# A change to a kernel

A Trainium2 kernel in raw Bass. Each change is traced through the code before it is run; then its result is given, and at the end why.

## The inputs

From the reference program:

~~~python
kernel_name = 'mk_gnn_preln_d1_gnn_r8_fece94'
_drawn_inputs = setup_inputs
def setup_inputs(seed: int=0):
    np.random.seed(seed)
    _w = jnp.asarray
    def _rec_inputs():
        import jax
        import jax.numpy as jnp
        _gk = jax.random.key(seed)
        x = -6.415e-05 + 1 * jax.random.normal(jax.random.fold_in(_gk, 1), (1250, 1024), jnp.float32)
        _s = jax.random.randint(jax.random.fold_in(_gk, 2), (20000,), 0, 1250, jnp.int32)
        _d = jax.random.randint(jax.random.fold_in(_gk, 3), (20000,), 0, 1250, jnp.int32)
        _loop = jnp.arange(1250, dtype=jnp.int32)
        src = jnp.concatenate([_s, _d, _loop])
        dst = jnp.concatenate([_d, _s, _loop])
        _o = jnp.argsort(dst, stable=True)
        src = src[_o]
        dst = dst[_o]
        return (x, src, dst)
    x, src, dst = _rec_inputs()
    def _L0_gnn_setup():
        import jax, jax.numpy as jnp
        import numpy as np
        N_NODES = 1250
        N_EDGES = 10000
        D = 1024
        def _sage_sum(h, src, dst, Ws, Wn, b):
            h_neigh = jax.ops.segment_sum(h[src], dst, num_segments=N_NODES)
            return h @ Ws + h_neigh @ Wn + b
        key = jax.random.key(seed)
        ks = jax.random.split(key, 8)
        s = 1.0 / np.sqrt(D)
        x = jax.random.normal(ks[0], (N_NODES, D), dtype=jnp.float32)
        edge_index = jax.random.randint(ks[1], (2, N_EDGES), 0, N_NODES, dtype=jnp.int32)
        Ws1 = jax.random.normal(ks[2], (D, D), dtype=jnp.float32) * s
        Wn1 = jax.random.normal(ks[3], (D, D), dtype=jnp.float32) * s
        b1 = jnp.zeros((D,), dtype=jnp.float32)
        Ws2 = jax.random.normal(ks[4], (D, D), dtype=jnp.float32) * s
        Wn2 = jax.random.normal(ks[5], (D, D), dtype=jnp.float32) * s
        b2 = jnp.zeros((D,), dtype=jnp.float32)
        return {'x': x, 'edge_index': edge_index, 'Ws1': Ws1, 'Wn1': Wn1, 'b1': b1, 'Ws2': Ws2, 'Wn2': Wn2, 'b2': b2}
    _L0_gnn_all = _L0_gnn_setup()
    _L0_gnn_in = {k: v for k, v in _L0_gnn_all.items() if k in ('Ws1', 'Wn1', 'b1', 'Ws2', 'Wn2', 'b2')}
    del _L0_gnn_all
    return {'x': x, 'src': src, 'dst': dst, 'L0_gnn_Ws1': _L0_gnn_in['Ws1'], 'L0_gnn_Wn1': _L0_gnn_in['Wn1'], 'L0_gnn_b1': _L0_gnn_in['b1'], 'L0_gnn_Ws2': _L0_gnn_in['Ws2'], 'L0_gnn_Wn2': _L0_gnn_in['Wn2'], 'L0_gnn_b2': _L0_gnn_in['b2']}
def setup_inputs(seed=0):
    import zlib
    import numpy as np
    out = dict(_drawn_inputs(seed))
    spreads = {'L0_gnn_b1': (0.0, 0.8), 'L0_gnn_b2': (0.0, 0.8)}
    factors = {}
    for name, (base, spread) in spreads.items():
        noise = np.random.default_rng([zlib.crc32(name.encode()), seed]).standard_normal(out[name].shape)
        drawn = base * np.exp(spread * noise) if base else spread * noise
        out[name] = jnp.asarray(drawn.astype(out[name].dtype))
    for name, factor in factors.items():
        out[name] = (out[name] * factor).astype(out[name].dtype)
    return out
~~~

## The kernel

This version passes the check below. Parts that the changes do not touch are left out, as marked.

~~~python
import concourse.bass as bass
from concourse import mybir
from contextlib import ExitStack
F32 = mybir.dt.float32
F32R = mybir.dt.float32r
F16 = mybir.dt.float16
I32 = mybir.dt.int32
ALU = mybir.AluOpType
ACT = mybir.ActivationFunctionType
P = 128
N = 1250
D = 1024
E = 41250
KF = D // P
NT = -(-N // P)
LAST = N - (NT - 1) * P
NPAD = NT * P
HALF = D // 2
HI, LO = 0, 1
PRODUCTS = ((HI, HI), (HI, LO), (LO, HI))
CH = ((0, 416), (416, 416), (832, 418))
WIN = 16
NW = NPAD // WIN
WPT = P // WIN
ROW = 5
ROWX = 16
EROWS = E // ROW
SAMPLE = 3
EP = 125
EPP = E // EP
RPP = EPP // ROW
NSAMP = RPP // SAMPLE
KEY = WIN + 2
ANY = 8
NCOL = NT * WIN
GROUP = 3
NG = -(-NW // GROUP)
HOT = 4
NS = NW // 2
SPW = WPT // 2
SLAB_LAG = 6
EPS = 1e-5
EARLY = 8
LEAD, SPAN = 0, 80
LO_LAG = 8
HOT_AHEAD = 3
def up(size):
    return -(-size // 32) * 32
def rows_of(t):
    return LAST if t == NT - 1 else P
def group_of(w):
    return w // GROUP
# ... lines 53 to 76 left out
def sync_order():
    ends = y1_ends()
    yield ("windows", EARLY - 1)
    for p, event in enumerate(stage1_order()):
        if event[:2] == ("y1", NT - 1):
            yield ("slab", event[2])
            if event[2] == 2:
                yield ("windows", EARLY)
        if event == ("y1", 2 * NT - 1, 6):
            yield ("w_st", 0)
        if p in ends:
            yield ("y1", ends[p])
            if ends[p] == NT - 1:
                yield ("windows", EARLY + 1)
# ... lines 91 to 108 left out
def gnn_kernel(nc, x, src, dst, ws1, wn1, b1, ws2, wn2, b2, out):
    edge_rows = nc.dram_tensor("edge_rows", (EROWS + P + 3, ROWX), F16, kind="Internal").ap()
    y1_dram = nc.dram_tensor("y1_dram", (N, D), F32, kind="Internal").ap()
    ctx = ExitStack()
    with ctx:
        base = up(nc.sbuf_base)
        def at(name, shape, dt, offset):
            return nc.alloc_sbuf_tensor_at(name, shape, dt, offset=base + offset)
        def sem(name):
            return ctx.enter_context(nc.semaphore(name))
        AT0 = 2 * KF * NPAD * 4
        R0 = AT0 + NT * NPAD * 4
        W0 = R0 + 2 * HALF * 4 * NT
        HT = at("HT", [P, 2, KF, NPAD], F32R, 0)
        AT = at("AT", [P, NT, NPAD], F32R, AT0)
        xin = at("xin", [P, NT, D], F32, AT0)
        hbuf = at("hbuf", [P, 2, D], F32, AT0 + NT * D * 4)
        W = at("W", [P, KF, 2, HALF], F32R, W0)
# ... lines 127 to 130 left out
        HOT_END = o
# ... lines 132 to 157 left out
        C0 = o
        h1T = at("h1T", [P, KF, N], F32, R0)
        ST0 = W0 + 5 * 2 * HALF * 4
# ... lines 161 to 164 left out
        y2 = at("y2", [P, NT, 2, HALF], F32R, R0)
        x_out = at("x_out", [P, 2, HALF], F32, W0 + KF * 2 * HALF * 4)
        b2_sb = at("b2_sb", [P, HALF], F32, W0 + KF * 2 * HALF * 4 + 2 * HALF * 4)
        o = max(C0, ST0 + 2 * D * 4 + 2 * NPAD * 4)
        b1_sb = at("b1_sb", [P, KF], F32, o); o += up(KF * 4)
# ... lines 170 to 176 left out
        unused = at("unused", [P, 8], F32, o); o += 32
# ... lines 178 to 181 left out
        PS = ctx.enter_context(nc.psum_tensor("PS", [P, 8, 512], F32))
        PSF = PS[:, :, :].rearrange("p b n -> p (b n)")
# ... lines 184 to 200 left out
        h1_done = sem("h1_done"); h1_freed = sem("h1_freed"); h1_hi = sem("h1_hi"); h1_lo = sem("h1_lo")
        tile_done = sem("tile_done"); y2_hi = sem("y2_hi"); tile_freed = sem("tile_freed")
        x2_in = [sem(f"x2_in_{i}") for i in range(2)]; x2_biased = sem("x2_biased")
        out_saved = [sem(f"out_saved_{i}") for i in range(2)]
        RING34 = (6, 7, 0, 1)
        BR1, Y1_BANKS = 6, 2
        COUNT_BANKS = (4, 5)
        ACH = ((0, 4), (4, 4), (8, 2))
        CHBANK = ((0, 1, 2), (3, 4, 5))
        block = ctx.enter_context(nc.Block())
        @block.sync
        def _(sp):
            def slab_used(use, k):
                if k == KF - 1 and use == 0:
                    sp.wait_ge(y1_done, NT)
                elif k == KF - 1 and use % 2 == 0:
                    sp.wait_ge(tile_done, use // 2 * 2 * NT - NT)
                else:
                    sp.wait_ge(w_used, sum((KF - 1, KF - 1, KF - 1, KF, KF - 1, KF)[:use]) + k + 1)
            def load_w(m, half, k):
                sp.dma_start(W_raw[:, k, LO, :],
                             m[k * P:(k + 1) * P, half * HALF:(half + 1) * HALF]).then_inc(w_raw[k], 16)
            def load_x_tile(t):
                r = rows_of(t)
# ... lines 225 to 264 left out
            for what, n in sync_order():
                if what == "slab":
                    slab_used(0, n)
                    load_w(wn1, 1, n)
                elif what == "w_st":
                    sp.wait_ge(w_used, KF - 1 + 2)
                    load_w_st(0)
                elif what == "windows":
# ... lines 273 to 294 left out
            sp.wait_ge(h1_done, KF - 1)
            for k in range(KF):
                if k == 5:
                    sp.wait_ge(wst_used, KF)
                if k == 7:
                    sp.wait_ge(h1_done, KF)
                load_w(wn2, 0, k)
            def load_x(t, half, r, n):
                if n >= 2:
                    sp.wait_ge(out_saved[n % 2], 16 * (n // 2))
                sp.dma_start(x_out[:r, n % 2, :],
                             x[t * P:t * P + r, half * HALF:(half + 1) * HALF]).then_inc(x2_in[n % 2], 16)
            for half in range(2):
                if half:
                    sp.wait_ge(x2_biased, NT)
                else:
                    sp.wait_ge(h1_done, KF)
                sp.dma_start(b2_sb[:, :], b2[half * HALF:(half + 1) * HALF].partition_broadcast(P)).then_inc(b2_in, 16)
                for k in range(KF):
                    slab_used(2 + 2 * half, k)
                    load_w(ws2, half, k)
                for t in range(NT):
                    n = half * NT + t
                    load_x(t, half, rows_of(t), n)
                    if t == NT - 1 and half == 0:
                        for k in range(KF):
                            slab_used(3, k)
                            load_w(wn2, 1, k)
                    if t:
                        r = rows_of(t - 1)
                        sp.wait_ge(tile_freed, 4 + 2 * NT * half + NT + t)
                        sp.dma_start(out[(t - 1) * P:(t - 1) * P + r, half * HALF:(half + 1) * HALF],
                                     x_out[:r, (n - 1) % 2, :]).then_inc(out_saved[(n - 1) % 2], 16)
                sp.wait_ge(tile_freed, 4 + 2 * NT * (half + 1))
                sp.dma_start(out[(NT - 1) * P:N, half * HALF:(half + 1) * HALF],
                             x_out[:LAST, (NT - 1) % 2, :]).then_inc(out_saved[(NT - 1) % 2], 16)
            for i in range(2):
                sp.wait_ge(out_saved[i], NT * 16)
        @block.gpsimd
        def _(pool):
            nc.gpsimd.memset(unused[:, 5:6], 0.0).then_inc(warm, 1)
            nc.gpsimd.memset(minus_half[:, :], -0.5).then_inc(pool_self, 1)
            nc.gpsimd.memset(pad_row[:, :], -1.0).then_inc(setup, 1)
            nc.gpsimd.memset(edge_f16[:, :, 3 * ROW:ROWX], 0.0).then_inc(setup, 1)
            nc.gpsimd.iota(win_start[:, :], pattern=[[WIN, NW]], base=0, channel_multiplier=0,
                           allow_small_or_imprecise_dtypes=True).then_inc(setup, 1)
            nc.gpsimd.memset(unused[:, 0:1], 0.0).then_inc(hot_free, 2 * HOT)
            nc.gpsimd.memset(unused[:, 2:3], 0.0).then_inc(y1_freed, Y1_BANKS)
            nc.gpsimd.memset(unused[:, 3:4], 0.0).then_inc(h1_freed, 3 + 1)
            nc.gpsimd.memset(unused[:, 4:5], 0.0).then_inc(tile_freed, 4)
            nc.gpsimd.memset(ident[:, :], 0.0).then_inc(pool_self, 1)
            pool.wait_ge(pool_self, 2)
            nc.gpsimd.affine_select(out=ident[:, :], in_=ident[:, :], compare_op=ALU.not_equal, fill=1.0,
                                    base=0, pattern=[[-1, P]], channel_multiplier=1).then_inc(setup, 1)
            nc.gpsimd.memset(ones_f16[:, :], 1.0).then_inc(setup, 1)
            nc.gpsimd.memset(ones[:, :], 1.0).then_inc(setup, 1)
            def w_low(n, k):
                pool.wait_ge(w_hi, n + 1)
                nc.gpsimd.tensor_tensor(W[:, k, LO, :], W_raw[:, k, LO, :], W[:, k, HI, :].bitcast(F32),
                                        ALU.subtract).then_inc(w_lo, 1)
# ... lines 355 to 379 left out
            for a in range(NT):
# ... lines 381 to 383 left out
                def in_pairs(field):
                    return rows[:, :, field * ROW:(field + 1) * ROW].rearrange("p (u e) i -> p u e i", e=2)
                def pairs(tile):
                    return tile[:, a * SPW:(a + 1) * SPW, :, :].rearrange("p u i e -> p u e i")
# ... lines 388 to 390 left out
                pool.wait_ge(clipped, 2 * a + 1)
                nc.gpsimd.tensor_scalar(place, place, -1.0, float(WIN), ALU.max, ALU.min).then_inc(clipped, 1)
                pool.wait_ge(clipped, 2 * a + 2)
                nc.gpsimd.tensor_tensor(pairs(pair_key), in_pairs(1), in_pairs(2), ALU.add).then_inc(rebased, 1)
            for half in range(2):
                pool.wait_ge(b2_in, 16 * (half + 1))
                for t in range(NT):
                    i, r = half * NT + t, rows_of(t)
                    pool.wait_ge(x2_in[i % 2], 16 * (i // 2 + 1))
                    nc.gpsimd.tensor_tensor(x_out[:r, i % 2, :], x_out[:r, i % 2, :], b2_sb[:r, :],
                                            ALU.add).then_inc(x2_biased, 1)
        @block.scalar
        def _(act):
            def w_high(n, k):
                act.wait_ge(w_raw[k], 16 * (n // KF + 1))
                nc.scalar.activation(W[:, k, HI, :], W_raw[:, k, LO, :], ACT.Copy).then_inc(w_hi, 1)
# ... lines 407 to 473 left out
            def stationary_high(j):
                w_st_high(j)
                y_st_high(j)
# ... lines 477 to 480 left out
            def h1_save(j, parity):
                act.wait_ge(h1_done, j + 1)
                for c, (o_, w_) in enumerate(CH):
                    nc.scalar.activation(h1T[:, bass.ds(j, 1), o_:o_ + w_], PS[:, CHBANK[parity][c], 0:w_].unsqueeze(1),
                                         ACT.Identity, bias=b1_sb[:, bass.ds(j, 1)]).then_inc(h1_freed, 1)
# ... lines 486 to 493 left out
            for k in range(5):
                w_high(2 * KF + k, k)
            act.wait_ge(wst_used, KF)
            act.wait_ge(h1_freed, 1 + 3 * KF)
            for k in range(KF - 1):
                nc.scalar.activation(HT[:, HI, k, 0:N], h1T[:, k, :], ACT.Copy).then_inc(h1_hi, 1)
            for k in (5, 6):
                w_high(2 * KF + k, k)
            act.wait_ge(h1_done, KF)
            for c, (o_, w_) in enumerate(CH):
                nc.scalar.activation(HT[:, HI, KF - 1, o_:o_ + w_], PS[:, CHBANK[1][c], 0:w_],
                                     ACT.Identity, bias=b1_sb[:, KF - 1:KF]).then_inc(h1_hi, 1)
            w_high(3 * KF - 1, KF - 1)
            n = 3 * KF
            for half in range(2):
                for t in range(NT):
                    if t == NT - 1:
                        for k in range(KF):
                            w_high(n, k)
                            n += 1
                    r, i = rows_of(t), 2 * NT * half + t
                    act.wait_ge(tile_done, i + 1)
                    nc.scalar.activation(y2[:r, t, HI, :], PS[:r, RING34[i % 4], :], ACT.Copy).then_inc(y2_hi, 1)
                if half == 0:
                    for k in range(KF):
                        w_high(n, k)
                        n += 1
        @block.vector
        def _(dve):
# ... lines 523 to 594 left out
            def w_low(n, k):
                dve.wait_ge(w_hi, n + 1)
                nc.vector.tensor_tensor(W[:, k, LO, :], W_raw[:, k, LO, :], W[:, k, HI, :].bitcast(F32),
                                        ALU.subtract).then_inc(w_lo, 1)
# ... lines 599 to 636 left out
            with dve.Fori(0, KF) as j:
# ... lines 638 to 643 left out
                nc.vector.tensor_tensor(y_st[:LAST, LO, NT - 1, :], y_st_raw[:LAST, LO, NT - 1, :],
                                        y_st[:LAST, HI, NT - 1, :].bitcast(F32), ALU.subtract).then_inc(yst_lo, 1)
            for k in range(5):
                w_low(2 * KF + k, k)
            for k in range(KF - 1):
                dve.wait_ge(h1_hi, k + 1)
                nc.vector.tensor_tensor(HT[:, LO, k, 0:N], h1T[:, k, :], HT[:, HI, k, 0:N].bitcast(F32),
                                        ALU.subtract).then_inc(h1_lo, 1)
            for k in (5, 6):
                w_low(2 * KF + k, k)
            for c, (o_, w_) in enumerate(CH):
                dve.wait_ge(h1_hi, KF + c)
                nc.vector.scalar_tensor_tensor(HT[:, LO, KF - 1, o_:o_ + w_], PS[:, CHBANK[1][c], 0:w_],
                                               b1_sb[:, KF - 1:KF], HT[:, HI, KF - 1, o_:o_ + w_].bitcast(F32),
                                               ALU.add, ALU.subtract).then_inc(h1_lo, 1)
            w_low(3 * KF - 1, KF - 1)
            for half in range(2):
                for t in range(NT):
                    r, n = rows_of(t), 2 * NT * half + t
                    if t == NT - 1:
                        for k in range(KF):
                            w_low((3 + 2 * half) * KF + k, k)
                    dve.wait_ge(y2_hi, NT * half + t + 1)
                    nc.vector.tensor_tensor(y2[:r, t, LO, :], PS[:r, RING34[n % 4], :], y2[:r, t, HI, :].bitcast(F32),
                                            ALU.subtract).then_inc(tile_freed, 1)
                for t in range(NT):
                    r, n = rows_of(t), 2 * NT * half + NT + t
                    if t == NT - 1 and half == 0:
                        for k in range(KF):
                            w_low(4 * KF + k, k)
                    dve.wait_ge(x2_biased, NT * half + t + 1)
                    dve.wait_ge(tile_done, n + 1)
                    i = (NT * half + t) % 2
                    nc.vector.tensor_tensor(x_out[:r, i, :], PS[:r, RING34[n % 4], :], x_out[:r, i, :],
                                            ALU.add).then_inc(tile_freed, 1)
        @block.tensor
        def _(pe):
            def count_window(w):
                g, col, (u, e) = group_of(w), w % GROUP * NCOL, divmod(w, 2)
                pe.wait_ge(hot_ready, u + 1)
                if w % GROUP == 0 and g >= 2:
                    pe.wait_ge(counts_saved, g - 1)
                for i in range(ROW):
                    ins = nc.tensor.matmul(PS[:, COUNT_BANKS[g % 2], col:col + NCOL], hot_m[:, u % HOT, i, :, e],
                                           hot_n[:, u % HOT, i, :, e], start=i == 0, stop=i == ROW - 1)
                ins.then_inc(hot_free, 1)
            def slab_products(bank, t, k, first, last):
                r = rows_of(t)
                for m, (a, b) in enumerate(PRODUCTS):
                    ins = nc.tensor.matmul(PS[:r, bank, :], HT[:, a, k, t * P:t * P + r], W[:, k, b, :],
                                           start=first and m == 0, stop=last and m == 2)
                return ins
# ... lines 696 to 763 left out
            def feature_tile(j, parity, dt):
# ... lines 765 to 774 left out
                for s in range(NT):
                    r = rows_of(s)
                    for part in (HI, LO):
                        for c, (o_, w_) in enumerate(CH):
                            ins = nc.tensor.matmul(PS[:, banks[c], 0:w_], y_st[:r, part, s, :].bitcast(dt),
                                                   AT[:r, s, o_:o_ + w_].bitcast(dt),
                                                   start=False, stop=s == NT - 1 and part == LO)
                ins.then_inc(h1_done, 1)
            def layer_two(half, dt):
                for t in range(NT):
                    pe.wait_ge(tile_freed, half * (2 * NT) + (t + 1))
                    if t in (0, 3, 6):
                        pe.wait_ge(h1_lo, KF + t // 3)
                    for k in range(KF):
                        if t == 0:
                            pe.wait_ge(w_lo, half * (2 * KF) + (2 * KF + k + 1))
                        ins = slab_products(RING34[t % 4], t, k, k == 0, k == KF - 1)
                        if k == KF - 1:
                            ins.then_inc(tile_done, 1)
                        elif t == NT - 1:
                            ins.then_inc(w_used, 1)
                for t in range(NT):
                    bank = RING34[(NT + t) % 4]
                    pe.wait_ge(tile_freed, half * (2 * NT) + (NT + t + 1))
                    for k in range(KF):
                        if t == 0:
                            pe.wait_ge(w_lo, half * (2 * KF) + (3 * KF + k + 1))
                        ins = slab_products(bank, t, k, k == 0, False)
                        if t == NT - 1:
                            ins.then_inc(w_used, 1)
                    if t == 0:
                        pe.wait_ge(tile_freed, half * (2 * NT) + (4 + NT))
                    for s in range(NT):
                        r = rows_of(s)
                        for part in (HI, LO):
                            ins = nc.tensor.matmul(PS[:rows_of(t), bank, :], AT[:r, s, t * P:t * P + rows_of(t)].bitcast(dt),
                                                   y2[:r, s, part, :].bitcast(dt),
                                                   start=False, stop=s == NT - 1 and part == LO)
                    ins.then_inc(tile_done, 1)
            for want, dt in ((0, F32R), (1, F32)):
                with pe.If(redo == want):
# ... lines 816 to 818 left out
                    with pe.Fori(0, 2) as half:
                        layer_two(half, dt)
def kernel(x, src, dst, L0_gnn_Ws1, L0_gnn_Wn1, L0_gnn_b1, L0_gnn_Ws2, L0_gnn_Wn2, L0_gnn_b2):
    import numpy as np
    import concourse.bacc as bacc
    from concourse.bass_utils import run_bass_kernel_spmd
    nc = bacc.Bacc("TRN2", target_bir_lowering=False, num_devices=1, dynamic_dma_scratch_size=1024)
    arrays, args = {}, []
    for name, a in (("x", x), ("src", src), ("dst", dst), ("ws1", L0_gnn_Ws1), ("wn1", L0_gnn_Wn1), ("b1", L0_gnn_b1),
                    ("ws2", L0_gnn_Ws2), ("wn2", L0_gnn_Wn2), ("b2", L0_gnn_b2)):
        a = np.ascontiguousarray(a)
        arrays[name + "_in"] = a
        args.append(nc.dram_tensor(name + "_in", a.shape, mybir.dt.from_np(a.dtype), kind="ExternalInput").ap())
    args.append(nc.dram_tensor("out_0", (N, D), F32, kind="ExternalOutput").ap())
    gnn_kernel(nc, *args)
    r = run_bass_kernel_spmd(nc, [arrays], core_ids=[0])
    return r.results[0]["out_0"]
~~~

## The check

Each version is built for the chip and then run in the instruction-level simulator with its race detector on. The run must end, and the outputs must be finite and agree with the reference within bounds. A version can fail by a data race, a semaphore race, a deadlock, NaN or inf, wrong values, a read of memory that it has not written, or a refusal by the build. The simulator fills memory that was never written with NaN and refuses most reads of bytes that still belong to an earlier tile.

## Change 1, to the kernel above

~~~diff
--- before.py
+++ after.py
@@ -44,6 +44,54 @@
 LEAD, SPAN = 0, 80
 LO_LAG = 8
 HOT_AHEAD = 3
+KB = KF // 2
+MB = NT // 2
+ROWS2 = MB * P
+LEFT = {1: ((0, 0), (1, 1), ALU.add), 2: ((1, 0), (1, 1), ALU.add), 3: ((0, 0),), 4: ((1, 1),),
+        5: ((0, 0), (0, 1), ALU.add), 6: ((1, 0), (0, 0), ALU.subtract), 7: ((0, 1), (1, 1), ALU.subtract)}
+RIGHT = {1: ((0, 0), (1, 1), ALU.add), 2: ((0, 0),), 3: ((0, 1), (1, 1), ALU.subtract), 4: ((1, 0), (0, 0), ALU.subtract),
+         5: ((1, 1),), 6: ((0, 0), (0, 1), ALU.add), 7: ((1, 0), (1, 1), ALU.add)}
+TARGETS = {1: ((0, 0, ALU.add), (1, 1, ALU.add)), 2: ((1, 0, ALU.add), (1, 1, ALU.subtract)),
+           3: ((0, 1, ALU.add), (1, 1, ALU.add)), 4: ((0, 0, ALU.add), (1, 0, ALU.add)),
+           5: ((0, 0, ALU.subtract), (0, 1, ALU.add)), 6: ((1, 1, ALU.add),), 7: ((0, 0, ALU.add),)}
+SEQUENCE = (("s", 3), ("s", 6), ("y", 7), ("s", 7), ("y", 4), ("s", 4), ("y", 1), ("s", 1), ("y", 5), ("s", 5),
+            ("y", 2), ("s", 2), ("y", 3), ("y", 6))
+STEPS = len(SEQUENCE) * KB
+PARTIALS = len(SEQUENCE) * MB
+BANKS2 = (6, 7, 0, 1, 2, 3, 4, 5)
+RAW_SLOTS = 3
+EARLY_RAW = KB
+def new_left(p):
+    return p == 0 or SEQUENCE[p - 1][1] != SEQUENCE[p][1]
+def left_number(p, k):
+    return sum(new_left(q) for q in range(p)) * KB - (not new_left(p)) * KB + k
+def left_is_sum(p):
+    return len(LEFT[SEQUENCE[p][1]]) == 3
+def right_is_sum(p):
+    return len(RIGHT[SEQUENCE[p][1]]) == 3
+def left_sums(p):
+    return sum(KB for q in range(p + 1) if new_left(q) and left_is_sum(q))
+def right_sums(n):
+    return sum(right_is_sum(q // KB) for q in range(n))
+def right_copies(n):
+    return sum(not right_is_sum(q // KB) for q in range(n % KB, n + 1, KB))
+def evictions():
+    seen = set()
+    for p, (what, m) in enumerate(SEQUENCE):
+        blocks = [(what, row, col) for row, col, _ in TARGETS[m]]
+        for i in range(MB):
+            for row, col, op in TARGETS[m]:
+                yield p, i, row, col, op, "ACT" if what == "y" and (what, row, col) not in seen else "DVE"
+        seen.update(blocks)
+def evicted(engine, g):
+    return sum(e[5] == engine and e[0] * MB + e[1] <= g for e in evictions())
+def writes_of(what, row, col, i):
+    seen, found = {"ACT": 0, "DVE": 0}, []
+    for p, j, r, c, _, engine in evictions():
+        seen[engine] += 1
+        if (SEQUENCE[p][0], r, c, j) == (what, row, col, i):
+            found.append((p, engine, seen[engine]))
+    return found
 def up(size):
     return -(-size // 32) * 32
 def rows_of(t):
@@ -156,16 +204,27 @@
         o = W0 + KF * 2 * HALF * 4
         y1_out = at("y1_out", [P, 2, HALF], F32, o); o += up(2 * HALF * 4)
         C0 = o
-        h1T = at("h1T", [P, KF, N], F32, R0)
+        h1T = at("h1T", [P, KF, NPAD], F32, R0)
         ST0 = W0 + 5 * 2 * HALF * 4
         W_st = at("W_st", [P, 2, KF, P], F32R, ST0)
         W_st_raw = at("W_st_raw", [P, 2, KF, P], F32, ST0)
         y_st = at("y_st", [P, 2, NT, P], F32R, ST0 + 2 * D * 4)
         y_st_raw = at("y_st_raw", [P, 2, NT, P], F32, ST0 + 2 * D * 4)
-        y2 = at("y2", [P, NT, 2, HALF], F32R, R0)
-        x_out = at("x_out", [P, 2, HALF], F32, W0 + KF * 2 * HALF * 4)
-        b2_sb = at("b2_sb", [P, HALF], F32, W0 + KF * 2 * HALF * 4 + 2 * HALF * 4)
-        o = max(C0, ST0 + 2 * D * 4 + 2 * NPAD * 4)
+        left = at("left", [P, KB, 2, ROWS2], F32R, W0)
+        left_sum = at("left_sum", [P, KB, 2, ROWS2], F32, W0)
+        o = ST0
+        raw = at("raw", [P, RAW_SLOTS, 2, HALF], F32, o); o += RAW_SLOTS * 2 * HALF * 4
+        right = at("right", [P, KB, 2, HALF], F32R, ST0 + 2 * D * 4 + 2 * NPAD * 4 - 2 * HALF * 4)
+        right_sum = at("right_sum", [P, KB, 2, HALF], F32, ST0 + 2 * D * 4 + 2 * NPAD * 4 - 2 * HALF * 4)
+        assert o <= ST0 + 2 * D * 4 + 2 * NPAD * 4 - 2 * HALF * 4
+        o = ST0 + 2 * D * 4 + 2 * NPAD * 4 + (KB - 1) * 2 * HALF * 4
+        s2 = at("s2", [P, NT, D], F32, 0)
+        y2 = at("y2", [P, NT, D], F32, NT * D * 4)
+        y2_low = at("y2_low", [P, NT, D], F32R, NT * D * 4)
+        y2_high = at("y2_high", [P, 2, NT, HALF], F32R, R0)
+        raw_early = at("raw_early", [P, EARLY_RAW, 2, HALF], F32, NT * D * 4)
+        b2_sb = at("b2_sb", [P, 2, 2, HALF], F32, NT * D * 4 + (NT - 2) * D * 4)
+        assert 2 * NT * D <= 2 * KF * NPAD
         b1_sb = at("b1_sb", [P, KF], F32, o); o += up(KF * 4)
         stats = at("stats", [P, 2, 2, 6], F32, o); o += up(2 * 2 * 6 * 4)
         mv = at("mv", [P, 2, 2], F32, o); o += 32
@@ -198,25 +257,37 @@
         g_self = sem("g_self"); g_ready = sem("g_ready"); g_free = sem("g_free"); g_counts = sem("g_counts"); g_saved = sem("g_saved"); g_written = sem("g_written")
         wst_in = sem("wst_in"); wst_hi = sem("wst_hi"); wst_lo = sem("wst_lo"); wst_used = sem("wst_used")
         yst_in = sem("yst_in"); yst_hi = sem("yst_hi"); yst_lo = sem("yst_lo")
-        h1_done = sem("h1_done"); h1_freed = sem("h1_freed"); h1_hi = sem("h1_hi"); h1_lo = sem("h1_lo")
-        tile_done = sem("tile_done"); y2_hi = sem("y2_hi"); tile_freed = sem("tile_freed")
-        x2_in = [sem(f"x2_in_{i}") for i in range(2)]; x2_biased = sem("x2_biased")
-        out_saved = [sem(f"out_saved_{i}") for i in range(2)]
-        RING34 = (6, 7, 0, 1)
+        h1_done = sem("h1_done"); h1_freed = sem("h1_freed"); h1_padded = sem("h1_padded")
+        raw_early_in = [sem(f"raw_early_in_{k}") for k in range(EARLY_RAW)]; raw_in = [sem(f"raw_in_{i}") for i in range(RAW_SLOTS)]
+        right_in = [sem(f"right_in_{k}") for k in range(KB)]
+        left_summed = sem("left_summed"); left_hi = sem("left_hi"); left_lo = sem("left_lo")
+        right_summed = sem("right_summed"); right_hi = sem("right_hi"); right_lo = sem("right_lo")
+        step_done = sem("step_done"); tile_done = sem("tile_done")
+        act_evicted = sem("act_evicted"); dve_evicted = sem("dve_evicted")
+        x2_in = [sem(f"x2_in_{half}") for half in range(2)]; x2_biased = [sem(f"x2_biased_{half}") for half in range(2)]
+        y2_hi = sem("y2_hi"); y2_lo = sem("y2_lo"); out_ready = sem("out_ready"); out_saved = sem("out_saved")
         BR1, Y1_BANKS = 6, 2
         COUNT_BANKS = (4, 5)
         ACH = ((0, 4), (4, 4), (8, 2))
         CHBANK = ((0, 1, 2), (3, 4, 5))
+        def h1_block(row, col, k):
+            return h1T[:, col * KB + k, row * ROWS2:(row + 1) * ROWS2]
+        def result(what, row, col, i):
+            return (s2 if what == "s" else y2)[:, row * MB + i, col * HALF:(col + 1) * HALF]
+        def wait_step(engine, n):
+            p, k = divmod(n, KB)
+            if k == KB - 1:
+                engine.wait_ge(tile_done, (p + 1) * MB)
+            else:
+                engine.wait_ge(step_done, p * (KB - 1) + k + 1)
         block = ctx.enter_context(nc.Block())
         @block.sync
         def _(sp):
-            def slab_used(use, k):
-                if k == KF - 1 and use == 0:
+            def slab_used(k):
+                if k == KF - 1:
                     sp.wait_ge(y1_done, NT)
-                elif k == KF - 1 and use % 2 == 0:
-                    sp.wait_ge(tile_done, use // 2 * 2 * NT - NT)
                 else:
-                    sp.wait_ge(w_used, sum((KF - 1, KF - 1, KF - 1, KF, KF - 1, KF)[:use]) + k + 1)
+                    sp.wait_ge(w_used, k + 1)
             def load_w(m, half, k):
                 sp.dma_start(W_raw[:, k, LO, :],
                              m[k * P:(k + 1) * P, half * HALF:(half + 1) * HALF]).then_inc(w_raw[k], 16)
@@ -264,7 +335,7 @@
                              ws1[:, j * P:(j + 1) * P].rearrange("(k p) c -> p k c", p=P)).then_inc(wst_in, 16)
             for what, n in sync_order():
                 if what == "slab":
-                    slab_used(0, n)
+                    slab_used(n)
                     load_w(wn1, 1, n)
                 elif what == "w_st":
                     sp.wait_ge(w_used, KF - 1 + 2)
@@ -292,44 +363,52 @@
                              y1_dram[0:(NT - 1) * P, j * P:(j + 1) * P].rearrange("(s p) c -> p s c", p=P)).then_inc(yst_in, 16)
                 sp.dma_start(y_st_raw[:LAST, LO, NT - 1, :],
                              y1_dram[(NT - 1) * P:N, j * P:(j + 1) * P]).then_inc(yst_in, 16)
-            sp.wait_ge(h1_done, KF - 1)
-            for k in range(KF):
-                if k == 5:
-                    sp.wait_ge(wst_used, KF)
-                if k == 7:
-                    sp.wait_ge(h1_done, KF)
-                load_w(wn2, 0, k)
-            def load_x(t, half, r, n):
-                if n >= 2:
-                    sp.wait_ge(out_saved[n % 2], 16 * (n // 2))
-                sp.dma_start(x_out[:r, n % 2, :],
-                             x[t * P:t * P + r, half * HALF:(half + 1) * HALF]).then_inc(x2_in[n % 2], 16)
+            def quarter(n, which, to):
+                what, m = SEQUENCE[n // KB]
+                row, col = RIGHT[m][which]
+                return sp.dma_start(to, (ws2 if what == "s" else wn2)[row * HALF + n % KB * P:row * HALF + (n % KB + 1) * P,
+                                                                      col * HALF:(col + 1) * HALF])
+            def load_right(n):
+                if right_is_sum(n // KB):
+                    r = right_sums(n)
+                    if r < EARLY_RAW:
+                        for which in range(2):
+                            quarter(n, which, raw_early[:, r, which, :]).then_inc(raw_early_in[r], 16)
+                    else:
+                        if r >= EARLY_RAW + RAW_SLOTS:
+                            sp.wait_ge(right_summed, r - RAW_SLOTS + 1)
+                        elif r == EARLY_RAW + RAW_SLOTS - 1:
+                            sp.wait_ge(h1_done, KF)
+                        for which in range(2):
+                            quarter(n, which, raw[:, (r - EARLY_RAW) % RAW_SLOTS, which, :]).then_inc(
+                                raw_in[(r - EARLY_RAW) % RAW_SLOTS], 16)
+                else:
+                    wait_step(sp, n - KB)
+                    quarter(n, 0, right_sum[:, n % KB, LO, :]).then_inc(right_in[n % KB], 16)
+            def load_x(half, t):
+                r = rows_of(t)
+                sp.dma_start(s2[:r, t, half * HALF:(half + 1) * HALF],
+                             x[t * P:t * P + r, half * HALF:(half + 1) * HALF]).then_inc(x2_in[half], 16)
+            sp.wait_ge(wst_used, KF)
+            for n in range(EARLY_RAW):
+                load_right(n)
+            for half in (1, 0):
+                sp.dma_start(b2_sb[:, half, 1, :], b2[half * HALF:(half + 1) * HALF].partition_broadcast(P)).then_inc(b2_in, 16)
+            for n in range(EARLY_RAW, EARLY_RAW + RAW_SLOTS - 1):
+                load_right(n)
+            for t in range(NT):
+                load_x(1, t)
+            for n in range(EARLY_RAW + RAW_SLOTS - 1, STEPS):
+                load_right(n)
+                if 2 * KB <= n < 2 * KB + NT:
+                    load_x(0, n - 2 * KB)
             for half in range(2):
-                if half:
-                    sp.wait_ge(x2_biased, NT)
-                else:
-                    sp.wait_ge(h1_done, KF)
-                sp.dma_start(b2_sb[:, :], b2[half * HALF:(half + 1) * HALF].partition_broadcast(P)).then_inc(b2_in, 16)
-                for k in range(KF):
-                    slab_used(2 + 2 * half, k)
-                    load_w(ws2, half, k)
                 for t in range(NT):
-                    n = half * NT + t
-                    load_x(t, half, rows_of(t), n)
-                    if t == NT - 1 and half == 0:
-                        for k in range(KF):
-                            slab_used(3, k)
-                            load_w(wn2, 1, k)
-                    if t:
-                        r = rows_of(t - 1)
-                        sp.wait_ge(tile_freed, 4 + 2 * NT * half + NT + t)
-                        sp.dma_start(out[(t - 1) * P:(t - 1) * P + r, half * HALF:(half + 1) * HALF],
-                                     x_out[:r, (n - 1) % 2, :]).then_inc(out_saved[(n - 1) % 2], 16)
-                sp.wait_ge(tile_freed, 4 + 2 * NT * (half + 1))
-                sp.dma_start(out[(NT - 1) * P:N, half * HALF:(half + 1) * HALF],
-                             x_out[:LAST, (NT - 1) % 2, :]).then_inc(out_saved[(NT - 1) % 2], 16)
-            for i in range(2):
-                sp.wait_ge(out_saved[i], NT * 16)
+                    r = rows_of(t)
+                    sp.wait_ge(out_ready, half * NT + t + 1)
+                    sp.dma_start(out[t * P:t * P + r, half * HALF:(half + 1) * HALF],
+                                 s2[:r, t, half * HALF:(half + 1) * HALF]).then_inc(out_saved, 16)
+            sp.wait_ge(out_saved, 2 * NT * 16)
         @block.gpsimd
         def _(pool):
             nc.gpsimd.memset(unused[:, 5:6], 0.0).then_inc(warm, 1)
@@ -341,7 +420,6 @@
             nc.gpsimd.memset(unused[:, 0:1], 0.0).then_inc(hot_free, 2 * HOT)
             nc.gpsimd.memset(unused[:, 2:3], 0.0).then_inc(y1_freed, Y1_BANKS)
             nc.gpsimd.memset(unused[:, 3:4], 0.0).then_inc(h1_freed, 3 + 1)
-            nc.gpsimd.memset(unused[:, 4:5], 0.0).then_inc(tile_freed, 4)
             nc.gpsimd.memset(ident[:, :], 0.0).then_inc(pool_self, 1)
             pool.wait_ge(pool_self, 2)
             nc.gpsimd.affine_select(out=ident[:, :], in_=ident[:, :], compare_op=ALU.not_equal, fill=1.0,
@@ -392,13 +470,37 @@
                 nc.gpsimd.tensor_scalar(place, place, -1.0, float(WIN), ALU.max, ALU.min).then_inc(clipped, 1)
                 pool.wait_ge(clipped, 2 * a + 2)
                 nc.gpsimd.tensor_tensor(pairs(pair_key), in_pairs(1), in_pairs(2), ALU.add).then_inc(rebased, 1)
-            for half in range(2):
-                pool.wait_ge(b2_in, 16 * (half + 1))
-                for t in range(NT):
-                    i, r = half * NT + t, rows_of(t)
-                    pool.wait_ge(x2_in[i % 2], 16 * (i // 2 + 1))
-                    nc.gpsimd.tensor_tensor(x_out[:r, i % 2, :], x_out[:r, i % 2, :], b2_sb[:r, :],
-                                            ALU.add).then_inc(x2_biased, 1)
+            pool.wait_ge(h1_done, 1)
+            nc.gpsimd.memset(h1T[:, :, N:NPAD], 0.0).then_inc(h1_padded, 1)
+            def add_bias(t):
+                r = rows_of(t)
+                pool.wait_ge(b2_in, 32)
+                pool.wait_ge(x2_in[0], 16 * NT)
+                nc.gpsimd.tensor_tensor(s2[:r, t, 0:HALF], s2[:r, t, 0:HALF], b2_sb[:r, 0, 1, :],
+                                        ALU.add).then_inc(x2_biased[0], 1)
+            pool.wait_ge(h1_padded, 1)
+            for n in range(STEPS):
+                (p, k), m = divmod(n, KB), SEQUENCE[n // KB][1]
+                if n >= KB and (right_is_sum(p) or new_left(p) and left_is_sum(p)):
+                    wait_step(pool, n - KB)
+                if new_left(p) and left_is_sum(p):
+                    a, b, op = LEFT[m]
+                    pool.wait_ge(h1_freed, 1 + 3 + 3 * (KB if a[1] == b[1] == 0 else KF))
+                    nc.gpsimd.tensor_tensor(left_sum[:, k, LO, :], h1_block(*a, k), h1_block(*b, k), op).then_inc(left_summed, 1)
+                if right_is_sum(p):
+                    r = right_sums(n)
+                    if r < EARLY_RAW:
+                        pool.wait_ge(raw_early_in[r], 32)
+                        if r == 0:
+                            pool.wait_ge(h1_done, KF)
+                        pair = raw_early[:, r, :, :]
+                    else:
+                        pool.wait_ge(raw_in[(r - EARLY_RAW) % RAW_SLOTS], 32 * ((r - EARLY_RAW) // RAW_SLOTS + 1))
+                        pair = raw[:, (r - EARLY_RAW) % RAW_SLOTS, :, :]
+                    nc.gpsimd.tensor_tensor(right_sum[:, k, LO, :], pair[:, 0, :], pair[:, 1, :],
+                                            RIGHT[m][2]).then_inc(right_summed, 1)
+                if 3 * KB <= n < 3 * KB + NT:
+                    add_bias(n - 3 * KB)
         @block.scalar
         def _(act):
             def w_high(n, k):
@@ -491,33 +593,47 @@
                     h1_save(2 * q + parity, parity)
             stationary_high(KF - 1)
             h1_save(KF - 2, 0)
-            for k in range(5):
-                w_high(2 * KF + k, k)
-            act.wait_ge(wst_used, KF)
-            act.wait_ge(h1_freed, 1 + 3 * KF)
-            for k in range(KF - 1):
-                nc.scalar.activation(HT[:, HI, k, 0:N], h1T[:, k, :], ACT.Copy).then_inc(h1_hi, 1)
-            for k in (5, 6):
-                w_high(2 * KF + k, k)
-            act.wait_ge(h1_done, KF)
-            for c, (o_, w_) in enumerate(CH):
-                nc.scalar.activation(HT[:, HI, KF - 1, o_:o_ + w_], PS[:, CHBANK[1][c], 0:w_],
-                                     ACT.Identity, bias=b1_sb[:, KF - 1:KF]).then_inc(h1_hi, 1)
-            w_high(3 * KF - 1, KF - 1)
-            n = 3 * KF
-            for half in range(2):
-                for t in range(NT):
-                    if t == NT - 1:
-                        for k in range(KF):
-                            w_high(n, k)
-                            n += 1
-                    r, i = rows_of(t), 2 * NT * half + t
-                    act.wait_ge(tile_done, i + 1)
-                    nc.scalar.activation(y2[:r, t, HI, :], PS[:r, RING34[i % 4], :], ACT.Copy).then_inc(y2_hi, 1)
-                if half == 0:
-                    for k in range(KF):
-                        w_high(n, k)
-                        n += 1
+            def evict(p):
+                for q, i, row, col, _, engine in evictions():
+                    if q == p and engine == "ACT":
+                        g = p * MB + i
+                        act.wait_ge(tile_done, g + 1)
+                        if (row, col) == (1, 1):
+                            act.wait_ge(x2_biased[0], NT)
+                        nc.scalar.activation(result("y", row, col, i), PS[:, BANKS2[g % 8], :], ACT.Copy).then_inc(act_evicted, 1)
+            def y2_split_high(half, t):
+                r = rows_of(t)
+                act.wait_ge(left_summed, left_sums(10 if half == 0 else len(SEQUENCE) - 1))
+                act.wait_ge(dve_evicted, writes_of("y", t // MB, half, t % MB)[-1][2])
+                nc.scalar.activation(y2_high[:r, 1 - half, t, :], y2[:r, t, half * HALF:(half + 1) * HALF],
+                                     ACT.Copy).then_inc(y2_hi, 1)
+            act.wait_ge(h1_padded, 1)
+            for n in range(STEPS):
+                (p, k), m = divmod(n, KB), SEQUENCE[n // KB][1]
+                if n == KB:
+                    h1_save(KF - 1, 1)
+                if new_left(p):
+                    if left_is_sum(p):
+                        act.wait_ge(left_summed, left_sums(p) - KB + k + 1)
+                        whole = left_sum[:, k, LO, :]
+                    else:
+                        if n >= KB:
+                            wait_step(act, n - KB)
+                        act.wait_ge(h1_freed, 1 + 3 + 3 * (KF if n >= KB else KB))
+                        whole = h1_block(*LEFT[m][0], k)
+                    nc.scalar.activation(left[:, k, HI, :], whole, ACT.Copy).then_inc(left_hi, 1)
+                if right_is_sum(p):
+                    act.wait_ge(right_summed, right_sums(n) + 1)
+                else:
+                    act.wait_ge(right_in[k], 16 * right_copies(n))
+                nc.scalar.activation(right[:, k, HI, :], right_sum[:, k, LO, :], ACT.Copy).then_inc(right_hi, 1)
+                if k == 2 and n >= KB:
+                    evict(p - 1)
+                if 11 * KB <= n < 11 * KB + NT:
+                    y2_split_high(0, n - 11 * KB)
+            evict(len(SEQUENCE) - 1)
+            for t in range(NT):
+                y2_split_high(1, t)
         @block.vector
         def _(dve):
             count = [0]
@@ -643,39 +759,59 @@
                                         y_st[:, HI, 0:NT - 1, :].bitcast(F32), ALU.subtract).then_inc(yst_lo, 1)
                 nc.vector.tensor_tensor(y_st[:LAST, LO, NT - 1, :], y_st_raw[:LAST, LO, NT - 1, :],
                                         y_st[:LAST, HI, NT - 1, :].bitcast(F32), ALU.subtract).then_inc(yst_lo, 1)
-            for k in range(5):
-                w_low(2 * KF + k, k)
-            for k in range(KF - 1):
-                dve.wait_ge(h1_hi, k + 1)
-                nc.vector.tensor_tensor(HT[:, LO, k, 0:N], h1T[:, k, :], HT[:, HI, k, 0:N].bitcast(F32),
-                                        ALU.subtract).then_inc(h1_lo, 1)
-            for k in (5, 6):
-                w_low(2 * KF + k, k)
-            for c, (o_, w_) in enumerate(CH):
-                dve.wait_ge(h1_hi, KF + c)
-                nc.vector.scalar_tensor_tensor(HT[:, LO, KF - 1, o_:o_ + w_], PS[:, CHBANK[1][c], 0:w_],
-                                               b1_sb[:, KF - 1:KF], HT[:, HI, KF - 1, o_:o_ + w_].bitcast(F32),
-                                               ALU.add, ALU.subtract).then_inc(h1_lo, 1)
-            w_low(3 * KF - 1, KF - 1)
+            def add_bias(t):
+                r = rows_of(t)
+                dve.wait_ge(b2_in, 32)
+                dve.wait_ge(x2_in[1], 16 * NT)
+                nc.vector.tensor_tensor(s2[:r, t, HALF:D], s2[:r, t, HALF:D], b2_sb[:r, 1, 1, :], ALU.add).then_inc(x2_biased[1], 1)
+            done = [0]
+            def evict(p):
+                what = SEQUENCE[p][0]
+                for q, i, row, col, op, engine in evictions():
+                    if q == p and engine == "DVE":
+                        g, t = p * MB + i, row * MB + i
+                        r = rows_of(t) if what == "s" else P
+                        earlier = [w for w in writes_of(what, row, col, i) if w[0] < p]
+                        if earlier:
+                            dve.wait_ge(dve_evicted if earlier[-1][1] == "DVE" else act_evicted, earlier[-1][2])
+                        else:
+                            dve.wait_ge(x2_biased[col], t + 1)
+                        dve.wait_ge(tile_done, g + 1)
+                        c = result(what, row, col, i)[:r, :]
+                        nc.vector.tensor_tensor(c, c, PS[:r, BANKS2[g % 8], :], op).then_inc(dve_evicted, 1)
+                        done[0] += 1
+            def y2_split_low(half, t):
+                r, c = rows_of(t), slice(half * HALF, (half + 1) * HALF)
+                dve.wait_ge(y2_hi, half * NT + t + 1)
+                nc.vector.tensor_tensor(y2_low[:r, t, c], y2[:r, t, c], y2_high[:r, 1 - half, t, :].bitcast(F32),
+                                        ALU.subtract).then_inc(y2_lo, 1)
+            for n in range(STEPS):
+                (p, k), m = divmod(n, KB), SEQUENCE[n // KB][1]
+                if n == KB - 1:
+                    for t in range(NT):
+                        add_bias(t)
+                if new_left(p):
+                    dve.wait_ge(left_hi, left_number(p, k) + 1)
+                    whole = left_sum[:, k, LO, :] if left_is_sum(p) else h1_block(*LEFT[m][0], k)
+                    nc.vector.tensor_tensor(left[:, k, LO, :], whole, left[:, k, HI, :].bitcast(F32),
+                                            ALU.subtract).then_inc(left_lo, 1)
+                dve.wait_ge(right_hi, n + 1)
+                nc.vector.tensor_tensor(right[:, k, LO, :], right_sum[:, k, LO, :], right[:, k, HI, :].bitcast(F32),
+                                        ALU.subtract).then_inc(right_lo, 1)
+                if k == 2 and n >= KB:
+                    evict(p - 1)
+                if 11 * KB <= n < 11 * KB + NT:
+                    y2_split_low(0, n - 11 * KB)
+            evict(len(SEQUENCE) - 1)
+            for t in range(NT):
+                y2_split_low(1, t)
             for half in range(2):
                 for t in range(NT):
-                    r, n = rows_of(t), 2 * NT * half + t
-                    if t == NT - 1:
-                        for k in range(KF):
-                            w_low((3 + 2 * half) * KF + k, k)
-                    dve.wait_ge(y2_hi, NT * half + t + 1)
-                    nc.vector.tensor_tensor(y2[:r, t, LO, :], PS[:r, RING34[n % 4], :], y2[:r, t, HI, :].bitcast(F32),
-                                            ALU.subtract).then_inc(tile_freed, 1)
-                for t in range(NT):
-                    r, n = rows_of(t), 2 * NT * half + NT + t
-                    if t == NT - 1 and half == 0:
-                        for k in range(KF):
-                            w_low(4 * KF + k, k)
-                    dve.wait_ge(x2_biased, NT * half + t + 1)
-                    dve.wait_ge(tile_done, n + 1)
-                    i = (NT * half + t) % 2
-                    nc.vector.tensor_tensor(x_out[:r, i, :], PS[:r, RING34[n % 4], :], x_out[:r, i, :],
-                                            ALU.add).then_inc(tile_freed, 1)
+                    g, r = PARTIALS + half * NT + t, rows_of(t)
+                    c = s2[:r, t, half * HALF:(half + 1) * HALF]
+                    dve.wait_ge(dve_evicted, done[0])
+                    dve.wait_ge(tile_done, g + 1)
+                    nc.vector.tensor_tensor(c, c, PS[:r, BANKS2[g % 8], :], ALU.add).then_inc(out_ready, 1)
         @block.tensor
         def _(pe):
             def count_window(w):
@@ -780,44 +916,53 @@
                                                    AT[:r, s, o_:o_ + w_].bitcast(dt),
                                                    start=False, stop=s == NT - 1 and part == LO)
                 ins.then_inc(h1_done, 1)
-            def layer_two(half, dt):
-                for t in range(NT):
-                    pe.wait_ge(tile_freed, half * (2 * NT) + (t + 1))
-                    if t in (0, 3, 6):
-                        pe.wait_ge(h1_lo, KF + t // 3)
-                    for k in range(KF):
-                        if t == 0:
-                            pe.wait_ge(w_lo, half * (2 * KF) + (2 * KF + k + 1))
-                        ins = slab_products(RING34[t % 4], t, k, k == 0, k == KF - 1)
-                        if k == KF - 1:
+            def bank_free(g):
+                if g < 8:
+                    if g >= 2:
+                        pe.wait_ge(h1_freed, 1 + 3 + 3 * (KF if BANKS2[g] > 2 else KF - 1))
+                elif g - 8 < PARTIALS:
+                    pe.wait_ge(act_evicted, evicted("ACT", g - 8))
+                    pe.wait_ge(dve_evicted, evicted("DVE", g - 8))
+                else:
+                    pe.wait_ge(out_ready, g - 8 - PARTIALS + 1)
+            def partial_products(p):
+                for k in range(KB):
+                    pe.wait_ge(left_lo, left_number(p, k) + 1)
+                    pe.wait_ge(right_lo, p * KB + k + 1)
+                    for i in range(MB):
+                        g = p * MB + i
+                        if k == 0:
+                            bank_free(g)
+                        for j, (a, b) in enumerate(PRODUCTS):
+                            ins = nc.tensor.matmul(PS[:, BANKS2[g % 8], :], left[:, k, a, i * P:(i + 1) * P], right[:, k, b, :],
+                                                   start=k == 0 and j == 0, stop=k == KB - 1 and j == 2)
+                        if k == KB - 1:
                             ins.then_inc(tile_done, 1)
-                        elif t == NT - 1:
-                            ins.then_inc(w_used, 1)
-                for t in range(NT):
-                    bank = RING34[(NT + t) % 4]
-                    pe.wait_ge(tile_freed, half * (2 * NT) + (NT + t + 1))
-                    for k in range(KF):
-                        if t == 0:
-                            pe.wait_ge(w_lo, half * (2 * KF) + (3 * KF + k + 1))
-                        ins = slab_products(bank, t, k, k == 0, False)
-                        if t == NT - 1:
-                            ins.then_inc(w_used, 1)
+                    if k < KB - 1:
+                        ins.then_inc(step_done, 1)
+            def neighbours(half, t, dt):
+                g = PARTIALS + half * NT + t
+                bank_free(g)
+                for s in range(NT):
+                    r = rows_of(s)
                     if t == 0:
-                        pe.wait_ge(tile_freed, half * (2 * NT) + (4 + NT))
-                    for s in range(NT):
-                        r = rows_of(s)
-                        for part in (HI, LO):
-                            ins = nc.tensor.matmul(PS[:rows_of(t), bank, :], AT[:r, s, t * P:t * P + rows_of(t)].bitcast(dt),
-                                                   y2[:r, s, part, :].bitcast(dt),
-                                                   start=False, stop=s == NT - 1 and part == LO)
-                    ins.then_inc(tile_done, 1)
+                        pe.wait_ge(y2_lo, half * NT + s + 1)
+                    for part in (HI, LO):
+                        y = y2_high[:r, 1 - half, s, :] if part == HI else y2_low[:r, s, half * HALF:(half + 1) * HALF]
+                        ins = nc.tensor.matmul(PS[:rows_of(t), BANKS2[g % 8], :],
+                                               AT[:r, s, t * P:t * P + rows_of(t)].bitcast(dt), y.bitcast(dt),
+                                               start=s == 0 and part == HI, stop=s == NT - 1 and part == LO)
+                ins.then_inc(tile_done, 1)
             for want, dt in ((0, F32R), (1, F32)):
                 with pe.If(redo == want):
                     with pe.Fori(0, KF // 2) as q:
                         for parity in range(2):
                             feature_tile(q * 2 + parity, parity, dt)
-                    with pe.Fori(0, 2) as half:
-                        layer_two(half, dt)
+                    for p in range(len(SEQUENCE)):
+                        partial_products(p)
+                    for half in range(2):
+                        for t in range(NT):
+                            neighbours(half, t, dt)
 def kernel(x, src, dst, L0_gnn_Ws1, L0_gnn_Wn1, L0_gnn_b1, L0_gnn_Ws2, L0_gnn_Wn2, L0_gnn_b2):
     import numpy as np
     import concourse.bacc as bacc
~~~

### Trace

1. Hunks in order.
 - Constants: KB=4, MB=5, ROWS2=640, a 14-entry SEQUENCE, STEPS=56, helper counts.
 - Allocation: h1T widened to 1280 columns; left, raw, right at W0/ST0; s2, y2, raw_early, b2_sb over HT; y2_high over R0; constants start at a later `o`.
 - Semaphores: the layer-two set is replaced; h1_block, result and wait_step are added.
 - Sync: slab_used loses its use argument; load_right and load_x streams are new.
 - Pool: h1T padding memset, left and right sums, add_bias for half 0; the tile_freed memset goes.
 - Scalar: left and right high parts, evictions, y2 high parts.
 - Vector: add_bias for half 1, low parts, evictions, final adds.
 - Tensor: partial_products and neighbours replace layer_two.

2. Space. HT takes 81920 bytes and AT 51200, so R0=133120; 40960 more gives W0=174080. h1T is 8*1280*4=40960 and ends at W0. left is 4*2*640*4=20480 and ends at ST0=194560. raw takes 12288 and ends at 206848. right starts at 194560+8192+10240-4096=208896 and ends at 225280, which equals the new `o`. A partition has 229376 bytes, leaving 4096 for the base, the 1024-byte scratch and the constants. Some constant lines are left out (170 to 176, 178 to 181), so the total cannot be formed. In HT, s2 is 0..40960, raw_early 40960..57344, and b2_sb 73728..81920.

3. Do the first sync loads overwrite live HT? `sp.wait_ge(wst_used, KF)` precedes them. The old ACT writes to HT used the same count; the increment itself lies in the left-out part of feature_tile. raw slots 0 and 1 cover 194560..202752, exactly W_st. Slot 2 enters y_st, and r=6 takes `sp.wait_ge(h1_done, KF)`. The first right sum enters y_st's tail, and Pool waits `h1_done, KF` at r=0.

4. Are the h1T pad columns written before they are read? Pool memsets `h1T[:, :, N:NPAD]` with h1_padded; ACT and Pool both wait on it, and DVE reads only after ACT's left_hi. h1_freed reaches 4+3*8=28, which is the value `1 + 3 + 3 * KF` asks for; ACT makes the eighth save at n==KB=4, before it needs 28.

5. Banks. For p=0, g=0..4 use banks 6,7,0,1,2; g=2..4 wait h1_freed 25, seven saves. For g=5..7, banks 3,4,5, the wait is 28. g=8 waits for evictions of g=0, made at n=6 on DVE. Does n=6 need p=1 products? Pool at n=6 waits wait_step(2), that is step_done 3 from p=0. No cycle there. The five groups of one p are in five different banks.

6. The raw ring. `right_is_sum` holds for m=3,6,7,4, so p=0..4 (s3, s6, y7, s7, y4) are all sums, and for n=0..19 r=right_sums(n)=n. Sync at r=7 waits right_summed 5, which covers r=4, the prior user of slot 0. At general r it waits `r - RAW_SLOTS + 1` = r-2. The reuse is sound: it lets sync run at most three sums ahead of Pool.

7. Can the x loads share this stream with Pool's bias adds? Sync runs
 `load_right(n)` then `if 2 * KB <= n < 2 * KB + NT: load_x(0, n - 2 * KB)`,
 so load_x(0,0) follows load_right(8), load_x(0,7) follows load_right(15), load_x(0,8) follows load_right(16), and load_x(0,9) follows load_right(17).
 Pool runs, after its sum for n, `if 3 * KB <= n < 3 * KB + NT: add_bias(n - 3 * KB)`, so add_bias(0) comes at n=12. Its wait is `pool.wait_ge(x2_in[0], 16 * NT)`, 160, which requires all ten loads and not only tile 0.

8. Values at that point. Pool has made sums n=0..12, so right_summed can be at most 13. Sync passes load_right(15), which needs 13, and issues load_x(0,7): eight loads, x2_in[0] up to 128. Next is load_right(16): r=16, and `sp.wait_ge(right_summed, r - RAW_SLOTS + 1)` asks for 14. The fourteenth increment is Pool's sum at n=13, behind add_bias(0) on the Pool queue. add_bias(0) needs 160, and the missing 32 come from load_x(0,8) and load_x(0,9), behind load_right(16) and load_right(17) on the sync queue.

9. Does anything break the ring? right_summed is incremented only by the right tensor_tensor on Pool. x2_in[0] is incremented only by load_x(0, t), since the earlier load_x(1, t) calls feed x2_in[1]. The b2_in wait of 32 was met long before. The Trainium skill (GPSIMD page) calls the engine's queue strict FIFO per core, and its DMA page puts the semaphore wait on the issuing sequencer before dispatch, so neither side can reach past its wait. Sync waits on Pool and Pool waits on sync, whatever the speeds.

10. Is n=12 reached at all? Pool at n=12 waits wait_step(8): p=2, k=0, so step_done 2*3+1=7. PE at p=2 uses g=10..14, needing evictions of g up to 6. evict(0) runs at n=6 and evict(1) at n=10. DVE at n=10 needs Pool's n=10, whose wait_step(6) is p=1, k=2; PE reaches that after evict(0). DVE's evict(0) needs x2_biased[1], fed by its own add_bias at n=3, after the ten load_x(1, t) issued before load_right(6). Those wait on nothing that comes later. For m=6 and y7, Pool's left sums need h1_freed 16 and 28, both delivered by ACT by n=4. Stage 12 is therefore reached. Had something stalled it sooner, the run would still not end.

11. Remaining places, briefly. y2 tile rows 8 and 9 of column 1 cover b2_sb's filled halves. The ACT write to block (1,1) waits `x2_biased[0], NT`. Half 1's reads are closed through DVE's own x2_biased[1] waits in evict(0), whose dve_evicted feeds PE's bank_free and then tile_done. The first y write over raw_early is at p=2, after Pool's p=0 sums, through right_lo and tile_done. y2 block operands have one PSUM input each on DVE, and Pool touches no PSUM. x2_in and raw_in are awaited only at full totals, which suits the page's rule that a shared DMA semaphore tells nothing at partial counts.

12. Weighing. No earlier race or illegal operand appears in the printed lines; the space total rests partly on left-out lines. The certain fault is the ring between sync's load_right(16) and Pool's add_bias(0): right_summed stays at 13 against 14, and x2_in[0] at 128 against 160. It occurs on every schedule. The forecast is that the run stops without ending, a deadlock.

Verdict before the run: it deadlocks (chance of passing: 3 in 100).

### Result

The version deadlocked.

~~~text
DeadlockException: Deadlock detected!
simulate(): machine quiescent with 23 timeline(s) still parked — deadlock:
  core 0 I-1274: parked on SemWait { wait: SyncWait { sync_type: semaphore, id: 203, ant_name: Some("x2_in_0"), wait_mode: sem_ge_imm, wait_value: Some(160), wait_reg: None }, receive_overhead_ns: 35 }
  core 0 I-1824: parked on SemWait { wait: SyncWait { sync_type: semaphore, id: 196, ant_name: Some("right_summed"), wait_mode: sem_ge_imm, wait_value: Some(14), wait_reg: None }, receive_overhead_ns: 8 }
  core 0 I-4452: parked on SemWait { wait: SyncWait { sync_type: semaphore, id: 197, ant_name: Some("right_hi"), wait_mode: sem_ge_imm, wait_value: Some(14), wait_reg: None }, receive_overhead_ns: 7 }
[cut]
~~~

## Trying a fix

Step 8 found this fault: I-1274 parked on x2_in_0 at 160 is add_bias(0), and I-1824 parked on right_summed at 14 is load_right(16). I-4452, on right_hi at 14, follows from the missing sum. The message is cut after these three.

~~~diff
--- before.py
+++ after.py
@@ -397,10 +397,9 @@
             for n in range(EARLY_RAW, EARLY_RAW + RAW_SLOTS - 1):
                 load_right(n)
-            for t in range(NT):
-                load_x(1, t)
+            for half in (1, 0):
+                for t in range(NT):
+                    load_x(half, t)
             for n in range(EARLY_RAW + RAW_SLOTS - 1, STEPS):
                 load_right(n)
-                if 2 * KB <= n < 2 * KB + NT:
-                    load_x(0, n - 2 * KB)
             for half in range(2):
                 for t in range(NT):
~~~

All ten load_x(0, t) now precede load_right(6), so x2_in[0] reaches 160 without any right_summed wait. They write the other columns of s2, under the same wst_used guard as load_x(1, t); counts and space stay unchanged. Pool's biases at n=12 to 21 precede DVE's needs at n=18 and n=26. The remaining risk is a race or wrong value later in the schedule, which the early stop could have hidden. Chance of passing: 85 in 100.

The patched version failed with a data race.

~~~text
PsumBankConflict: PSUM bank conflict (core 0): DVE READ(PS) and the earlier Activation READ(PS) both use PSUM bank 2, partitions 0-31, and nothing orders them: the earlier instruction is Activation instruction #177 and engine DVE is only synchronized with Activation instructions through #176. Two engines may not access one 2048-byte PSUM bank within the same 32-partition quadrant at the same time, reads included and whether or not their bytes overlap (here partitions 0-127 on Activation and 0-127 on DVE): the bank is one single-ported RAM per partition and the hardware does not arbitrate. On trn2 the NEFF runs to completion and NRT reports TRAINIUM_NC_ERROR_TYPE_PSUM_COLLISION (NRT_EXEC_COMPLETED_WITH_ERR, code 1004), a colliding read can return corrupted data and a colliding Activation or DVE write is mostly dropped; measured for every pairing of a PE write, an Activation read or write and a DVE read or write in one block, clean across quadrants and across banks. Order the two with a semaphore wait, or put them on different banks. (neuron-cc's scheduler fences such pairs, in a pass 
~~~

### A second try, on top of the first

The ring is gone; the run now shows a fault it hid. By the message, DVE reads PSUM bank 2 unordered with Activation instruction #177, DVE being synchronized only through #176. The evictions() rule sends y4's block (1, 0), written first at p=4, to ACT and its block (0, 0), already written at p=2, to DVE. Both copies read one bank: g=20 gives BANKS2[4], bank 2. Each engine waits for tile_done; DVE's earlier-write wait reaches only p=2's copy. The same split recurs at p=6 (y1) and p=8 (y5). The repair tried here orders the two reads. Letting DVE wait for act_evicted through the same g covers all three products. PE already waits for both engines in bank_free before it overwrites the bank.

~~~diff
--- before.py
+++ after.py
@@ -776,4 +776,6 @@
                         else:
                             dve.wait_ge(x2_biased[col], t + 1)
+                        if what == "y":
+                            dve.wait_ge(act_evicted, evicted("ACT", g))
                         dve.wait_ge(tile_done, g + 1)
                         c = result(what, row, col, i)[:r, :]
~~~

At g=20 the added wait asks for 6: five ACT copies of p=2 and the first of p=4. ACT makes that copy at n=22 from tile_done alone, without DVE's eviction of p=4, so no ring forms. At p=6 ACT also needs x2_biased[0] at 10, reached at Pool's n=21. At p=8 the copies again depend on tile_done. A later race or wrong values could still be hidden behind this stop. Chance of passing: 84 in 100.

The patched version passed the check.

The patched version passed the check, and it was not run on a chip. The first run confirms the first hunk; the second hunk ran only with it. Both cure their faults. They give up the interleaving of column 0's x loads with the right loads, and leave no two reads of one bank unordered in y4, y1 and y5, an overlap that the chip does not allow. "I-1824 parked on right_summed at 14 is load_right(16)" is unsupported: the message names no engine, and ACT asks for 14 too.

## Why change 1 failed

The deciding rule is the code's: each instruction stream takes its waits in order. Before the change, Pool waited for one x tile at a time, `pool.wait_ge(x2_in[i % 2], 16 * (i // 2 + 1))`, so a bias never needed loads queued behind a later wait. A chip would hang too, since the DMA page puts semaphore waits on the issuing sequencer.

The second fault has another rule, from the Trainium skill (PSUM page): two engines may not access one bank in the same quadrant at once, two reads included. Waiting for PE's `tile_done` on both engines orders each after the matmul, not one after the other. Before the change, DVE's `dve.wait_ge(y2_hi, NT * half + t + 1)` put its read of the bank after ACT's.

The trace in hindsight. The forecast was right, by the right cause. Steps 7 and 8 decided it; their 128 against 160 and 13 against 14 recount correctly.

Step 6 lists "`right_is_sum` holds for m=3,6,7,4"; m=1 is a sum too. n=0..19 and r=n still hold.

Step 9 credits "GPSIMD page" with strict FIFO per core; the TensorE page states it.

The results settle step 10: stage 12 is reached. Step 3 rested on the left-out wst_used increment and step 2's total on left-out constants; the patched version passes with both unchanged.

Step 5 did not ask about two readers of one bank.

To carry over. When a change interleaves two load streams on one queue and a consumer waits for one stream's full total, count how many of those loads can be issued before the other stream's ring blocks on that same consumer. When it lets two engines access one PSUM bank in the same quadrant, reads included, look for waits that order the two, directly or through a third engine.
